# A change to a kernel

A Trainium2 kernel in Tile. Each change is traced through the code before it is run; then its result is given, and at the end why.

## The inputs

From the reference program:

~~~python
kernel_name = 'mk_gnn_resnorm_d1_gnn_r8_23a17b'
~~~

The reference program's inputs, by name, type and shape:

~~~text
x: float32 [12500, 160]
src: int32 [400000]
dst: int32 [400000]
edge_attr_4: float32 [400000, 4]
edge_attr_64: float32 [400000, 64]
node_vec1: float32 [12500, 1]
L0_gnn_lin1_ws: float32 [64, 64]
L0_gnn_lin1_wv: float32 [32, 32]
L0_gnn_fc_w1: float32 [64, 64]
L0_gnn_fc_w2: float32 [64, 224]
L0_gnn_sc_ws: float32 [64, 96]
L0_gnn_sc_wv: float32 [32, 32]
L0_gnn_lin2_ws: float32 [96, 96]
L0_gnn_lin2_wv: float32 [128, 32]
~~~

## The kernel

This version passes the check below.

~~~python
import math
from contextlib import ExitStack
import concourse.bass as bass
import concourse.tile as tile
from concourse import mybir
from concourse.bass import ds
from concourse.masks import make_identity
from concourse._compat import with_exitstack
F32 = mybir.dt.float32
I32 = mybir.dt.int32
I16 = mybir.dt.int16
BF16 = mybir.dt.bfloat16
U8 = mybir.dt.uint8
AF = mybir.ActivationFunctionType
OP = mybir.AluOpType
AX = mybir.AxisListType
ENG = mybir.EngineType
PSUM = bass.MemoryType.PSUM
P = 128
S = 64
V = 32
V3 = 3 * V
D = S + V3
TB = 5
BG = 25
EG = BG * TB * P
BT = 3
EB = BT * P
W = 16
Q = 4
KB = 4
SIDE = KB * BT
CT = 2 * SIDE
AHEAD = 3 * CT
NF = 4
OWN = 900
BATCH = 16
TURNS = "A"
SLOTS = (2,2,2,2)
EARLY = 4
LEAD = 8
MARGIN = 128
LATE = 7
NO = 16
NWT = 224
NPR = 2 * S + 3 * V3
ROWS = 4 * W
CYC = [(i, (i + 1) % 3, (i + 2) % 3) for i in range(3)]
PIECE = {k: n for n, k in enumerate(
    ("w2a", "w2b", "D0", "D1", "D2", "C0", "C1", "C2", "w1a", "w1b", "B0", "B1", "B2"))}
@with_exitstack
def gnn_kernel(
    ctx: ExitStack,
    tc: tile.TileContext,
    x,
    xs_t,
    xv_t,
    attr,
    src,
    dst,
    dst_b,
    ea,
    es_t,
    lin1_ws,
    lin1_wv,
    fc_w1,
    fc_w2,
    sc_ws,
    sc_wv,
    lin2_ws,
    lin2_wv,
    out,
):
    nc = tc.nc
    N = x.shape[0]
    NT = attr.shape[1]
    NP = NT * P
    G = src.shape[0]
    GT = src.shape[2]
    TT = G * GT
    NB = -(-TT // BT)
    RATE = round(N / NB)
    assert NP >= N - 1 + W
    consts = ctx.enter_context(tc.tile_pool(name="consts", bufs=1))
    dram = ctx.enter_context(tc.tile_pool(name="dram", bufs=1, space=bass.MemoryType.DRAM))
    h_tab = dram.tile([N, D], F32, name="h_tab")
    bounds = dram.tile([1, NB], I32, name="bounds")
    of_tile = dram.tile([1, NB * BT], I32, name="of_tile")
    least = dram.tile([1, 1], I32, name="least")
    in_order = ctx.enter_context(ExitStack())
    in_order.enter_context(tc.manual_schedule(
        engines={ENG.PE, ENG.DVE, ENG.Activation, ENG.Pool, ENG.SP}))
    rel = consts.tile([P, TT], I16, name="rel")
    rows = consts.tile([1, NB], I32, name="rows")
    early = consts.tile([1, 1], F32, name="early")
    zero = consts.tile([P, 1], F32, name="zero")
    nc.vector.memset(zero, 0.0)
    ones = consts.tile([1, P], F32, name="ones")
    nc.vector.memset(ones, 1.0)
    again = consts.tile([1, 1], I32, name="again")
    redo = consts.tile([1, 1], I32, name="redo")
    loads = ctx.enter_context(tc.tile_pool(name="loads", bufs=2))
    ends = ctx.enter_context(ExitStack())
    ends_pool = ends.enter_context(tc.tile_pool(name="ends", bufs=1))
    def quads(halves):
        out = []
        for t in range(0, max(halves), 2):
            out.append([(half, u) for half in range(2) for u in range(t, t + 2) if u < halves[half]])
        return out
    chunks = [(c, (SIDE, SIDE)) for c in range(0, TT - CT + 1, CT)]
    left = len(chunks) * CT
    if left < TT:
        assert BT <= TT - left < 2 * BT
        chunks.append((left, (BT, TT - left - BT)))
    def tile_of(c, half, u):
        t0, halves = chunks[c]
        return t0 + half * halves[0] + u
    steps = []
    for c, (_, halves) in enumerate(chunks):
        for i, slots in enumerate(quads(halves)):
            steps.append((c, i, [(tile_of(c, half, u), half, u) for half, u in slots]))
    slot_of = {}
    for _, _, tiles in steps:
        for t, _, _ in tiles:
            slot_of[t] = len(slot_of)
    aheads = {}
    def ahead(t):
        a0 = t // AHEAD * AHEAD
        if a0 not in aheads:
            n = min(AHEAD, TT - a0)
            idx = loads.tile([P, AHEAD], I32, name="idx")
            eat = loads.tile([P, AHEAD, 4], F32, name="eat")
            k = 0
            while k < n:
                g, u = divmod(a0 + k, GT)
                m = min(n - k, GT - u)
                nc.sync.dma_start(idx[:, k:k + m], src[g][:, u:u + m])
                nc.sync.dma_start(eat[:, k:k + m].rearrange("p t k -> p (t k)"),
                                  ea[g].rearrange("p t k -> p (t k)")[:, 4 * u:4 * (u + m)])
                k += m
            aheads[a0] = a0, idx, eat
        return aheads[a0]
    def index(t):
        a0, idx, _ = ahead(t)
        return idx[:, t - a0:t - a0 + 1]
    def by_slots(out, of, n, f):
        m = n // CT
        for u in range(SIDE if m else 0):
            at = u // 2 * 4 + u % 2
            o, i = out[:, at:at + 1], of[:, u:u + 1]
            f(bass.AP(tensor=o.tensor, offset=o.offset,
                      ap=[o.ap[0], [CT * o.ap[1][0], m], [2 * o.ap[1][0], 2], *o.ap[2:]]),
              bass.AP(tensor=i.tensor, offset=i.offset,
                      ap=[i.ap[0], [CT * i.ap[1][0], m], [SIDE * i.ap[1][0], 2], *i.ap[2:]]),
              u // BT, m)
        return m * CT
    def blocks_of(j):
        c, k = divmod(j, KB)
        n = -(-chunks[c][1][0] // BT)
        return 2 * KB * c + k, 2 * KB * c + n + k
    def in_pairs(a):
        return a.rearrange("o (c k h) -> o h c k", k=KB, h=2)
    ess = {}
    def load_chunk(c, queue=nc.sync):
        if c in ess:
            return
        t0, halves = chunks[c]
        es = ess[c] = loads.tile([2 * S, SIDE * P], F32, name="es")
        for half, n in enumerate(halves):
            to = es[half * S:(half + 1) * S]
            e0 = (t0 + half * halves[0]) * P
            queue.dma_start(to[:, :n * P], es_t[:, e0:e0 + n * P])
    ident = consts.tile([P, P], F32, name="ident")
    make_identity(nc, ident)
    iota_i = consts.tile([P, W], I32, name="iota_i")
    nc.gpsimd.iota(iota_i, pattern=[[1, W]], base=0, channel_multiplier=0)
    eps = consts.tile([P, 1], F32, name="eps")
    nc.vector.memset(eps, 1e-5)
    w1 = consts.tile([2 * S, 2 * S], F32, name="w1")
    nc.vector.memset(w1, 0.0)
    w2 = consts.tile([2 * S, NWT], F32, name="w2")
    l2 = consts.tile([P, 11, V3], F32, name="l2")
    nc.vector.memset(l2, 0.0)
    share = ends_pool.tile([1, NB], I32, name="share")
    even = NB // (2 * KB) * 2 * KB
    U = 4
    dt = ends_pool.tile([P, TT], I32, name="dt")
    base_f = ends_pool.tile([1, NB], F32, name="base_f")
    assert N % 4 == 0
    QN = N // 4
    CH = U * P
    starts = list(range(0, QN, CH))
    starts = starts[-1:] + starts[:-1]
    with tc.tile_pool(name="nodes", bufs=len(starts)) as nodes, tc.tile_pool(
        name="nodes_ps", bufs=6, space=PSUM
    ) as nps, tc.tile_pool(name="z_ps", bufs=2, space=PSUM) as zps:
        loaded = []
        def load(c0):
            cn = min(CH, QN - c0)
            xw = nodes.tile([P, 2, 2, CH], F32, name="xw")
            xz = nodes.tile([P, CH], F32, name="xz")
            for k, m in enumerate((xs_t, xv_t)):
                nc.sync.dma_start(xw[:, k, :, :cn],
                                  bass.AP(tensor=m.tensor, offset=m[0:1, c0:c0 + 1].offset,
                                          ap=[[2 * QN, P], [QN, 2], [1, cn]]))
            z = xv_t[2 * V:2 * V + 1, c0:c0 + 1]
            nc.sync.dma_start(xz[:, :cn], bass.AP(tensor=z.tensor, offset=z.offset,
                                                  ap=[[QN, P], [1, cn]]))
            loaded.append((c0, cn, xw, xz))
        load(starts[0])
        def spread(w, ap):
            return bass.AP(tensor=w.tensor, offset=w.offset, ap=[*ap, [1, w.shape[1]]])
        ws = ends_pool.tile([P, S], F32, name="ws")
        nc.scalar.dma_start(ws, spread(lin1_ws, [[S, S], [0, 2]]))
        wv = ends_pool.tile([P, V], F32, name="wv")
        for i in range(2):
            nc.scalar.dma_start(wv[i * S:(i + 1) * S], spread(lin1_wv, [[V, V], [0, 2]]))
        wz = ends_pool.tile([P, V], F32, name="wz")
        nc.scalar.dma_start(wz, spread(lin1_wv, [[V, V], [0, 4]]))
        NQ = -(-QN // P)
        at_k = ends_pool.tile([P, 4, NQ], F32, name="at_k")
        for q in range(4):
            t0, s = divmod(q * QN, P)
            nc.gpsimd.dma_start(at_k[:P - s, q], attr[s:, t0:t0 + NQ])
            if s:
                m = min(NQ, NT - t0 - 1)
                assert m == NQ or P - s >= QN - (NQ - 1) * P
                nc.gpsimd.dma_start(at_k[P - s:, q, :m], attr[:s, t0 + 1:t0 + 1 + m])
        nc.gpsimd.iota(share[:, :even], pattern=[[2 * KB * RATE, even // (2 * KB)], [RATE, KB], [KB * RATE, 2]],
                       base=0, channel_multiplier=0)
        nc.gpsimd.iota(share[:, even:], pattern=[[RATE, NB - even]], base=even * RATE, channel_multiplier=0)
        for c0 in starts[1:3]:
            load(c0)
        nc.scalar.dma_start(dt[0:1], dst[0:1])
        at = consts.tile([P, NT], F32, name="at")
        nc.scalar.dma_start(at, attr)
        for c0 in starts[3:]:
            load(c0)
        at_q = at_k.rearrange("p q b -> p b q")
        l1s = consts.tile([P, 2, S], F32, name="l1s")
        l1v = consts.tile([P, 2, 2, V], F32, name="l1v")
        l1z = consts.tile([P, 4, V], F32, name="l1z")
        halves = ends_pool.tile([P, 2], F32, name="halves")
        sides = ends_pool.tile([P, 2, 2], F32, name="sides")
        quarter = ends_pool.tile([P, 4], F32, name="quarter")
        nc.vector.tensor_reduce(halves, ident.rearrange("p (r h) -> p h r", h=2), AX.X, OP.add)
        nc.vector.tensor_scalar_mul(halves, halves, 1.0 / math.sqrt(S))
        nc.vector.tensor_mul(l1s, ws[:, None, :].to_broadcast([P, 2, S]),
                             halves[:, :, None].to_broadcast([P, 2, S]))
        nc.vector.tensor_reduce(sides, ident.rearrange("p (i r h) -> p h i r", i=2, h=2), AX.X, OP.add)
        nc.vector.tensor_scalar_mul(sides, sides, 1.0 / math.sqrt(V))
        nc.vector.tensor_mul(l1v, wv[:, None, None, :].to_broadcast([P, 2, 2, V]),
                             sides[:, :, :, None].to_broadcast([P, 2, 2, V]))
        nc.vector.tensor_reduce(quarter, ident.rearrange("p (c q) -> p q c", q=4), AX.X, OP.add)
        nc.vector.tensor_scalar_mul(quarter, quarter, 1.0 / math.sqrt(V))
        nc.vector.tensor_mul(l1z, wz[:, None, :].to_broadcast([P, 4, V]),
                             quarter[:, :, None].to_broadcast([P, 4, V]))
        scales = []
        def scale(most):
            for m, by in scales[:most]:
                nc.vector.tensor_scalar_mul(m, m, by)
            del scales[:most]
        def block_diagonal(name, w, n, scale, queue=nc.scalar):
            k = w.shape[0]
            m = consts.tile([n * k, n * k], F32, name=name)
            nc.vector.memset(m, 0.0)
            for i in range(n):
                queue.dma_start(m[i * k:(i + 1) * k, i * k:(i + 1) * k], w)
            if scale != 1.0:
                scales.append((m, scale))
            return m
        index(0)
        raw = ends_pool.tile([2 * S, NWT], F32, name="raw")
        for half in range(2):
            r = slice(half * S, (half + 1) * S)
            nc.sync.dma_start(w1[r, r], fc_w1)
            nc.sync.dma_start(raw[r], fc_w2)
        def bases():
            firsts = dt[0:1, 0:(even - 1) * BT + 1:BT].rearrange("o (c h k) -> o h c k", k=KB, h=2)
            for half in range(2):
                nc.vector.tensor_copy(in_pairs(rows[:, :even])[:, half], firsts[:, half])
            nc.vector.tensor_copy(rows[:, even:], dt[0:1, even * BT:(NB - 1) * BT + 1:BT])
            nc.vector.tensor_copy(base_f, rows)
            nc.vector.tensor_sub(share, rows, share)
            nc.vector.tensor_reduce(early, share, AX.X, OP.min)
            nc.vector.tensor_scalar(early, early, -float(MARGIN), None, op0=OP.is_lt)
        for c0, cn, xw, xz in loaded:
            if c0 == 3 * CH:
                bases()
            ht = nodes.tile([P, U, 4, D], F32, name="ht", bufs=3)
            pz = zps.tile([P, U, 4, V], F32, name="pz")
            b0 = c0 // P
            nb = -(-cn // P)
            blocks = [slice(u * P, min(cn, (u + 1) * P)) for u in range(nb)]
            n = min(cn, P)
            assert all(c.stop - c.start == n for c in blocks)
            for u, c in enumerate(blocks):
                nc.tensor.matmul(pz[:n, u].rearrange("p q c -> p (q c)"), xz[:, c],
                                 l1z.rearrange("p q c -> p (q c)"), start=True, stop=True)
            nc.vector.tensor_mul(
                ht[:n, :nb, :, P:], pz[:n, :nb],
                at_q[:n, b0:b0 + nb, :, None].to_broadcast([n, nb, 4, V]))
            for u, c in enumerate(blocks):
                ps = nps.tile([P, 2, 2, 2, S], F32, name="hp")
                for s in range(2):
                    for k, m in enumerate((l1s.rearrange("p h c -> p (h c)"),
                                           l1v.rearrange("p h i c -> p (h i c)"))):
                        nc.tensor.matmul(ps[:n, :, s, k], xw[:, k, s, c], m, start=True, stop=True)
                nc.vector.tensor_mul(
                    ht[:n, u, :, :P], ps[:n].rearrange("p h s k c -> p (h s) (k c)"),
                    at_q[:n, b0 + u, :, None].to_broadcast([n, 4, P]))
                to = h_tab.rearrange("(q r) d -> r q d", q=4)[c0 + u * P:c0 + u * P + n]
                if n == P:
                    nc.gpsimd.dma_start(to, ht[:, u])
                else:
                    for q in range(4):
                        nc.gpsimd.dma_start(to[:, q], ht[:n, u, q])
    lo_ps = ends.enter_context(tc.tile_pool(name="lo_ps", bufs=1, space=PSUM))
    lo = lo_ps.tile([P, -(-NB // 512) * 512], F32, name="lo")
    for b0 in range(0, NB, 512):
        b1 = min(NB, b0 + 512)
        nc.tensor.matmul(lo[:, b0:b1], ones, base_f[:, b0:b1], start=True, stop=True)
    load_chunk(0, nc.gpsimd)
    nc.gpsimd.dma_start(dt, dst)
    half_at = consts.tile([P, NT], F32, name="half_at")
    nc.vector.tensor_scalar_mul(half_at, at, 0.5)
    iota = consts.tile([P, W], F32, name="iota")
    nc.vector.tensor_copy(iota, iota_i)
    at_c = 0
    for a, b in ((64, 128), (0, 64), (192, 224), (160, 192), (128, 160)):
        nc.vector.tensor_scalar_mul(w2[:, at_c:at_c + b - a], raw[:, a:b], 1.0 / math.sqrt(64))
        at_c += b - a
    scs = consts.tile([S, V3], F32, name="scs")
    nc.sync.dma_start(scs, sc_ws)
    scv = block_diagonal("scv", sc_wv, 3, 1.0 / math.sqrt(V), nc.sync)
    al_s = 0.25 / math.sqrt(96)
    al_v = 0.25 / math.sqrt(128)
    maps = [("s", 0, ("w1a", "w1b"), lin2_ws, 0, 0, al_s)]
    maps += [("v", 0, (f"B{i}",), lin2_wv, S, i * V, al_v) for i in range(3)]
    for i, j, l in CYC:
        maps += [("s", 1 + i, (f"C{i}",), lin2_ws, S, 0, al_s / math.sqrt(3)),
                 ("v", 1 + i, ("w2a", "w2b"), lin2_wv, 0, i * V, al_v),
                 ("v", 1 + i, (f"D{j}",), lin2_wv, S + V, l * V, -al_v / math.sqrt(2)),
                 ("v", 1 + i, (f"D{l}",), lin2_wv, S + V, j * V, al_v / math.sqrt(2))]
    terms = {}
    for to, part, pieces, w, r0, c0, by in maps:
        for k, piece in enumerate(pieces):
            four, at_p = divmod(PIECE[piece], 4)
            if four == 3:
                at_p = 3 - (len(PIECE) - 1) % 4 + at_p
            m = terms.setdefault((to, part, four), len(terms))
            at_r = at_p * V
            r = l2[at_r:at_r + V, m, c0:c0 + w.shape[1]]
            nc.sync.dma_start(r, w[r0 + k * V:r0 + (k + 1) * V])
            scales.append((r, by))
    assert len(terms) == 11
    scales.append((scs, 1.0 / math.sqrt(S)))
    def relative(out, of, b0, m):
        l = lo[:, 2 * b0:2 * b0 + 1]
        nc.vector.tensor_tensor(
            out, of, bass.AP(tensor=l.tensor, offset=l.offset,
                             ap=[l.ap[0], [2 * KB * l.ap[1][0], m], [l.ap[1][0], 2]]), op=OP.subtract)
    for t in range(by_slots(rel, dt, TT, relative), TT):
        nc.vector.tensor_tensor(rel[:, slot_of[t]:slot_of[t] + 1], dt[:, t:t + 1],
                                lo[:, t // BT:t // BT + 1], op=OP.subtract)
    ends.close()
    sums = ctx.enter_context(tc.tile_pool(name="sums", bufs=1))
    acc = sums.tile([V3, 2, NP], F32, name="acc")
    ZP = 16
    assert NP % ZP == 0
    def clear(k):
        c = slice(k * (NP // ZP), (k + 1) * (NP // ZP))
        nc.scalar.copy(acc[:, :, c], zero[:V3, :, None].to_broadcast([V3, 2, NP // ZP]))
    class Banks:
        def __init__(self, pool, name, cols, bufs):
            self.tiles = [pool.tile([P, cols], F32, name=f"{name}{k}") for k in range(bufs)]
            self.next = 0
        def tile(self, shape, dtype, name, tag=None):
            t = self.tiles[self.next]
            self.next = (self.next + 1) % len(self.tiles)
            flat = t[:shape[0], :math.prod(shape[1:])]
            names = "abc"[:len(shape) - 1]
            return flat.rearrange(f"p ({' '.join(names)}) -> p {' '.join(names)}",
                                  **dict(zip(names[1:], shape[2:])))
    def hidden(pool, psum, es, halves, t0, n):
        ph = psum.tile([2 * S, Q * P], F32, name="ph", tag="misc")
        hid = pool.tile([2 * S, Q * P], F32, name="hid")
        ends = [max(0, min(n, m - t0)) for m in halves]
        assert ends[0] >= ends[1]
        for k, c0, c1 in ((2 * S, 0, ends[1]), (S, ends[1], ends[0])):
            if c1 > c0:
                c = slice(c0 * P, c1 * P)
                nc.tensor.matmul(ph[:k, c], w1[:k, :k], es[:k, t0 * P + c0 * P:t0 * P + c1 * P],
                                 start=True, stop=True)
                nc.scalar.activation(hid[:k, c], ph[:k, c], AF.Silu, scale=1.0 / math.sqrt(64))
        return hid
    def gather(pool, idx, behind=None):
        hg = pool.tile([P, Q, D], F32, name="hg")
        for t, i in enumerate(idx):
            got = nc.gpsimd.indirect_dma_start(
                out=hg[:, t, :], out_offset=None, in_=h_tab,
                in_offset=bass.IndirectOffsetOnAxis(ap=i, axis=0))
            if behind and behind.get(t) is not None:
                tc.add_manual_dep(got.ins, behind[t], mybir.DependencyInfo(
                    mybir.DependencyClass.Sync, mybir.DependencyReason.DATA), reason="pace")
        return hg
    own = [n for n in range(OWN + EARLY + 6, len(steps) - 4, OWN) if len(steps[n][2]) == Q]
    by_bytes = h_tab.rearrange("n d -> (n d)").bitcast(U8)
    row_bytes = 4 * D
    def places(pool, n):
        at_bytes = pool.tile([Q, P], I32, name="at_bytes")
        for k, (t, _, _) in enumerate(steps[n][2]):
            g, u = divmod(t, GT)
            with nc.allow_non_contiguous_dma(reason="the indices of one tile"):
                nc.sync.dma_start(at_bytes[k:k + 1], src[g][:, u:u + 1].rearrange("p u -> u p"))
        return at_bytes
    queues = {"S": (ENG.SP, nc.sync), "A": (ENG.Activation, nc.scalar)}
    supply, begun = [], {"S": [], "A": []}
    turn_of = [0]
    all_landed = []
    def rows_of(pool, at_bytes):
        hq = pool.tile([P, Q, D], F32, name="hq")
        landed = tc.alloc_semaphore(f"landed{len(all_landed)}")
        group = f"rows{len(all_landed)}"
        all_landed.append(landed)
        flat_hq = hq.rearrange("p t d -> p (t d)").bitcast(U8)
        left = {(t, p) for t in range(Q) for p in range(P)}
        def batch(t, p0, engine, queue):
            _, values = nc.values_load_multi_w_load_instructions(
                at_bytes[t:t + 1, p0:p0 + BATCH], engines=[engine], min_val=0,
                max_val=(N - 1) * row_bytes,
                skip_runtime_bounds_check_because="every entry of src is the index of a node")
            def one(p, v):
                left.discard((t, p))
                row = queue.dma_start(flat_hq[p:p + 1, t * row_bytes:(t + 1) * row_bytes],
                                      by_bytes[ds(v, row_bytes)][None])
                row.then_inc(landed, 16)
                tc.no_tile_sem_insts.add(row.ins.name)
                tc.add_to_no_dep_group(group, row.ins)
            return [lambda p=p, v=v: one(p, v) for p, v in enumerate(values, p0)]
        def all_there():
            tc.declare_fence(nc.vector.wait_ge(landed, 16 * Q * P).ins, group=group)
            return hq
        return all_there, [lambda engine, queue, t=t, p0=p0: batch(t, p0, engine, queue)
                           for t in range(Q) for p0 in range(0, P, BATCH)], left
    def some_rows(most):
        for _ in range(most):
            who = TURNS[turn_of[0]]
            turn_of[0] = (turn_of[0] + 1) % len(TURNS)
            if not begun[who] and supply:
                begun[who].extend(supply.pop(0)(*queues[who]))
            if begun[who]:
                begun[who].pop(0)()
    weighed, summed = [], []
    def weights(psum, hid, slots):
        pw = psum.tile([P, Q, 256], F32, name="pw")
        for t, (half, c) in sorted(enumerate(slots), key=lambda k: (k[1][1], k[1][0])):
            r = slice(half * S, (half + 1) * S)
            weighed.append(nc.tensor.matmul(pw[:, t, :NWT], hid[r, c * P:(c + 1) * P], w2[r],
                                            start=True, stop=True).ins.name)
        return pw
    def products(pool, pw, hg, n, between=None):
        pr = pool.tile([P, Q, NPR], F32, name="pr", bufs=3)
        full = pr[:, :n, PIECE["w2a"] * V:]
        two = bass.AP(tensor=full.tensor, offset=full.offset,
                      ap=[full.ap[0], full.ap[1], [(PIECE["w1a"] - PIECE["w2a"]) * V, 2], [1, S]])
        nc.vector.tensor_mul(
            two,
            pw[:, :n, :2 * S].rearrange("p t (k c) -> p t k c", k=2),
            hg[:, :n, None, :S].to_broadcast([P, n, 2, S]))
        if between:
            between.pop(0)()
        for k, first in enumerate(("D0", "C0", "B0")):
            first = PIECE[first] * V
            nc.vector.tensor_mul(
                pr[:, :n, first:first + V3].rearrange("p t (i c) -> p t i c", i=3),
                pw[:, :n, None, 2 * S + k * V:2 * S + (k + 1) * V].to_broadcast([P, n, 3, V]),
                hg[:, :n, S:].rearrange("p t (i c) -> p t i c", i=3))
            if between:
                between.pop(0)()
        return pr
    def select(pool, r, e):
        oh = pool.tile([P, W], F32, name="oh")
        nc.vector.tensor_tensor(oh, r.to_broadcast([P, W]), iota, op=OP.is_equal)
        sel = pool.tile([P, 1, 4, W], F32, name="sel1")
        nc.vector.tensor_mul(sel, oh[:, None, None, :].to_broadcast([P, 1, 4, W]),
                             e[:, None, :, None].to_broadcast([P, 1, 4, W]))
        return sel
    sorted_eat = {}
    def by_slot(t):
        a0, _, eat = ahead(t)
        if a0 not in sorted_eat:
            n = min(AHEAD, TT - a0)
            eas = loads.tile([P, AHEAD, 4], F32, name="eas")
            m = n // CT
            for u in range(0, SIDE if m else 0, 2):
                o, i = eas[:, 2 * u:2 * u + 1], eat[:, u:u + 1]
                nc.scalar.copy(
                    bass.AP(tensor=o.tensor, offset=o.offset,
                            ap=[o.ap[0], [4 * CT, m], [4, 2], [8, 2], [1, 4]]),
                    bass.AP(tensor=i.tensor, offset=i.offset,
                            ap=[i.ap[0], [4 * CT, m], [4, 2], [4 * SIDE, 2], [1, 4]]))
            m *= CT
            for k in range(m, n):
                o = slot_of[a0 + k] - a0
                nc.scalar.copy(eas[:, o], eat[:, k])
            sorted_eat[a0] = eas
        return sorted_eat[a0]
    def one_hot(tiles, pw):
        n = len(tiles)
        t0 = slot_of[tiles[0][0]]
        oh = pw[:, :n, NWT:NWT + W]
        nc.vector.tensor_tensor(oh, rel[:, t0:t0 + n, None].to_broadcast([P, n, W]),
                                iota[:, None, :].to_broadcast([P, n, W]), op=OP.is_equal)
        return oh
    def select_quad(pool, tiles, oh):
        n = len(tiles)
        u = slot_of[tiles[0][0]] % AHEAD
        sel = pool.tile([P, Q, 4, W], F32, name="sel", bufs=3)
        nc.vector.tensor_mul(
            sel[:, :n], oh[:, :, None, :].to_broadcast([P, n, 4, W]),
            by_slot(tiles[0][0])[:, u:u + n, :, None].to_broadcast([P, n, 4, W]))
        return sel
    def add_tile(pa, half, sel, t, pr, start, stop):
        summed.append(nc.tensor.matmul(pa[half * ROWS:(half + 1) * ROWS, :NPR],
                                       sel[:, t].rearrange("p k w -> p (k w)"), pr,
                                       start=start, stop=stop).ins.name)
    def turned(psum, sa, tt, b, n):
        pt = psum.tile([P, 512], F32, name="pt", tag="misc")
        k = n * ROWS
        for four in range(4):
            c = min(four * P, NPR - P)
            nc.tensor.transpose(pt[:, four * P:four * P + k], sa[:k, c:c + P], ident[:k, :k])
        by = pt.rearrange("c (f b k n) -> c f k b n", f=4, b=2, k=4)
        nc.scalar.copy(tt[:, :6, b:b + n].rearrange("c (f k) b n -> c f k b n", f=2),
                       by[:, :2, 1:, :n])
        nc.scalar.copy(tt[:, 6:, b:b + n], by[:, 2:, 0, :n])
    def second(pool, psum, tt, nb):
        po = psum.tile([V3, 2, NO, W], F32, name="po", tag="misc")
        for k, to in enumerate("sv"):
            of = [key for key in terms if key[0] == to]
            for n, (_, part, four) in enumerate(of):
                assert part and four < 2 or not part and four >= 2
                r = slice(P - V if four == 3 else 0, P)
                a = tt[r, four * 3 + part - 1 if part else 4 + four]
                nc.tensor.matmul(po[:, k, :nb], l2[r, terms[to, part, four]], a[:, :nb],
                                 start=(n == 0), stop=(n == len(of) - 1))
        os = pool.tile([V3, 2, NO, W], F32, name="os", bufs=1)
        nc.scalar.copy(os[:, :, :nb], po[:, :, :nb])
        return os
    def add(base, os, b):
        window = acc[:, :, ds(base, W)]
        nc.vector.tensor_add(window, window, os[:, :, b])
    def finish(fin, psum, t0, nt, p, most=NF):
        whole = nt if p == P else nt - 1
        xt = fin.tile([P, most, D], F32, name="xt", bufs=2)
        held = []
        if whole < nt:
            nc.vector.memset(xt[:, whole], 0.0)
        parts = [(slice(t0 * P, (t0 + whole) * P), slice(0, whole), P)] if whole else []
        if whole < nt:
            parts.append((slice((t0 + whole) * P, (t0 + whole) * P + p), slice(whole, nt), p))
        for nodes_of, k, n in parts:
            nc.sync.dma_start(xt[:n, k], x[nodes_of, :].rearrange("(t p) d -> p t d", p=n))
        def turn(k):
            if not held:
                held.extend(fin.tile([P, most, *shape], F32, name=name) for name, shape in (
                    ("g", [V3]), ("y", [D]), ("st", [6]), ("mv", [2]), ("rs", [])))
            g, y = held[:2]
            c = (t0 + k) * P
            pp = psum.tile([P, 512], F32, name="pp", tag="misc")
            for m in range(2):
                nc.tensor.transpose(pp[:, m * V3:(m + 1) * V3], acc[:, m, c:c + P], ident[:V3, :V3])
            half = half_at[:, t0 + k:t0 + k + 1]
            nc.scalar.activation(g[:, k], pp[:, :V3], AF.Tanh, scale=half)
            pg = pp[:, 2 * V3:2 * V3 + D]
            def gate():
                nc.vector.scalar_tensor_tensor(pg[:, :S], g[:, k, :S], 1.0, pp[:, :S],
                                               op0=OP.add, op1=OP.mult)
                nc.vector.scalar_tensor_tensor(
                    pg[:, S:].rearrange("p (c i) -> p i c", i=3),
                    g[:, k, None, S:].to_broadcast([P, 3, V]), 1.0,
                    pp[:, V3:2 * V3].rearrange("p (i c) -> p i c", i=3),
                    op0=OP.add, op1=OP.mult)
                nc.vector.scalar_tensor_tensor(y[:, k], pg, half, xt[:, k],
                                               op0=OP.mult, op1=OP.add)
            return gate
        def moments():
            _, y, st, mv, _ = held
            for k in range(nt):
                nc.vector.bn_stats(st[:, k], y[:, k])
            for k in range(nt):
                nc.vector.bn_aggr(mv[:, k], st[:, k])
        def root():
            mv, rs = held[3:]
            nc.scalar.activation(rs[:, :nt], mv[:, :nt, 1], AF.Sqrt, bias=eps)
        def norm():
            _, y, _, mv, rs = held
            nc.vector.reciprocal(rs[:, :nt], rs[:, :nt])
            for k in range(nt):
                nc.vector.tensor_scalar(y[:, k], y[:, k], mv[:, k, 0:1], rs[:, k:k + 1],
                                        op0=OP.subtract, op1=OP.mult)
            for nodes_of, k, n in parts:
                nc.sync.dma_start(out[nodes_of, :].rearrange("(t p) d -> p t d", p=n), y[:n, k])
        return [lambda k=k: turn(k) for k in range(nt)] + [
            moments, root, norm]
    tiles_of_nodes = -(-N // P)
    LAST = NF
    jobs = [(t, min(NF, tiles_of_nodes - LAST - t), P)
            for t in range(0, tiles_of_nodes - LAST, NF)]
    last_job = (tiles_of_nodes - LAST, LAST, N - (tiles_of_nodes - 1) * P)
    with tc.tile_pool(
        name="fin", bufs=1
    ) as fin, tc.tile_pool(
        name="mine", bufs=2
    ) as mine, tc.tile_pool(
        name="late", bufs=2
    ) as late, tc.tile_pool(name="edge", bufs=2) as edge, tc.tile_pool(
        name="deep", bufs=5
    ) as deep, tc.tile_pool(name="banks", bufs=1, space=PSUM) as banks:
        pw_ps = Banks(banks, "pw", Q * 256, 2)
        pa_ps = Banks(banks, "pa", 512, 2)
        misc_ps = Banks(banks, "misc", 512, 2)
        hids = {}
        def farthest(pool):
            far = pool.tile([P, 2], F32, name="far", bufs=1)
            def of(k, op):
                nc.vector.tensor_reduce(far[:, k:k + 1], rel, AX.X, op)
            def both():
                nc.vector.tensor_scalar(far[:, 0:1], far[:, 0:1], -float(W - 1), None, op0=OP.add)
                nc.vector.tensor_scalar(far[:, 1:2], far[:, 1:2], -1.0, None, op0=OP.mult)
                nc.vector.tensor_tensor(far[:, 0:1], far[:, 0:1], far[:, 1:2], op=OP.max)
                pf = misc_ps.tile([1, P], F32, name="pf", tag="misc")
                nc.tensor.transpose(pf, far[:, 0:1], ident)
                out = pool.tile([1, 1], F32, name="out_of", bufs=1)
                nc.vector.tensor_reduce(out, pf, AX.X, OP.max)
                nc.vector.tensor_scalar(again, out, 0.0, float(G), op0=OP.is_gt, op1=OP.mult)
                nc.vector.tensor_scalar(out, out, 0.0, None, op0=OP.is_gt)
                nc.vector.tensor_tensor(redo, early, out, op=OP.max)
            return {20: lambda: of(0, OP.max), 22: lambda: of(1, OP.min), 24: both}
        def fetch(n):
            if n < len(steps):
                c, i, tiles = steps[n]
                if i == 0:
                    load_chunk(c)
                for t, _, _ in tiles:
                    ahead(t)
        at_of, hq_of, left_of = {}, {}, {}
        def fetch_rows(n):
            for m in own:
                if n == max(1, m - OWN - EARLY - 8):
                    at_of[m] = places(mine, m)
                if n == m - OWN - EARLY - 4:
                    nc.vector.tensor_scalar_mul(at_of[m], at_of[m], float(row_bytes))
                if n == m - OWN - EARLY - 1:
                    hq_of[m], jobs, left_of[m] = rows_of(mine, at_of[m])
                    supply.extend(jobs)
                assert n != m - EARLY - 2 or not left_of[m]
            some_rows(SLOTS[0])
        def hide(n):
            if n >= len(steps):
                return
            c, i, _ = steps[n]
            if i % 2:
                return
            load_chunk(c)
            hids[c, i // 2] = hidden(edge, misc_ps, ess[c], chunks[c][1], 2 * i, 4)
        CHN = 500
        def self_connection(c0):
            cn = min(CHN, N - c0)
            xs = loads.tile([S, CHN], F32, name="xs2", bufs=1)
            nc.sync.dma_start(xs[:, :cn], xs_t[:, c0:c0 + cn])
            xv = loads.tile([V3, CHN], F32, name="xv2", bufs=1)
            nc.sync.dma_start(xv[:, :cn], xv_t[:, c0:c0 + cn])
            def part(k, w, t):
                p = misc_ps.tile([V3, CHN], F32, name="psc", tag="misc")
                nc.tensor.matmul(p[:, :cn], w, t[:, :cn], start=True, stop=True)
                return lambda: nc.vector.tensor_add(acc[:, k, c0:c0 + cn], acc[:, k, c0:c0 + cn],
                                                    p[:, :cn])
            return [lambda: part(0, scs, xs), lambda: part(1, scv, xv)]
        pas = {}
        tts = {}
        turns = []
        maps_due, turns_due, adds = [], [], []
        def due(queue, n):
            out = []
            while queue and queue[0][0] <= n:
                out.append(queue.pop(0)[1:])
            return out
        def close(j, n):
            sa = late.tile([P, NPR], F32, name="sa")
            nc.scalar.copy(sa, pas.pop(j)[:, :NPR])
            turns_due.append((n + (1 if n + LATE >= len(steps) else 2), j, sa))
        def turn_blocks(n, j, sa):
            if not turns:
                tts[0] = late.tile([P, 8, NO, W], F32, name="tt", bufs=1)
            turned(misc_ps, sa, tts[0], len(turns), 2)
            turns.extend((2 * j, 2 * j + 1))
            if len(turns) == NO or NB - 2 * j - 2 in (30, 20, 10, 4, 0):
                done = list(turns)
                turns.clear()
                maps_due.append((n + 1, done))
        def output(n, blocks):
            while adds:
                for a in add_up(adds[0][0]):
                    add(*a)
            os = second(late, misc_ps, tts[0], len(blocks))
            at_base = {}
            run = sorted(blocks)
            while run:
                m = 1
                while m < len(run) and run[m] == run[0] + m:
                    m += 1
                _, values = nc.values_load_multi_w_load_instructions(
                    rows[0:1, run[0]:run[0] + m], engines=[ENG.DVE], min_val=0, max_val=N - 1,
                    skip_runtime_bounds_check_because="every entry of dst is the index of a node")
                at_base.update(zip(run[:m], values))
                run = run[m:]
            soon = n + LATE >= len(steps)
            adds.extend((n + (1 if soon else 2), b, os, k, at_base[b]) for k, b in enumerate(blocks))
        assert NB % 2 == 0
        ended = set()
        def sum_up(n, tiles, pr, sel):
            for slot, (t, half, u) in sorted(enumerate(tiles), key=lambda k: (k[1][2], k[1][1])):
                k, m = divmod(u, BT)
                j = t // CT * KB + k
                b = blocks_of(j)[half]
                assert b == t // BT
                if j not in pas and m == 0:
                    pas[j] = pa_ps.tile([P, 512], F32, name="pa")
                stop = m == BT - 1 or t == TT - 1
                add_tile(pas[j], half, sel, slot, pr[:, slot], start=(m == 0), stop=stop)
                if stop:
                    ended.add(b)
                    if set(blocks_of(j)) <= ended:
                        close(j, n)
        def add_up(n):
            if not adds or adds[0][0] > n:
                return []
            _, b, os, k, base = adds.pop(0)
            waiting.discard(blocks_of(b // 2)[b % 2])
            return [(base, os, k)]
        waiting = set(range(NB))
        to_do = list(jobs)
        turning, doing = [], []
        def begin():
            if to_do and not turning and not doing:
                t, nt, p = to_do[0]
                end = (t + nt - 1) * P + p
                if not waiting or min(waiting) * RATE >= end + MARGIN:
                    job = finish(fin, misc_ps, *to_do.pop(0))
                    turning.extend(job[:nt])
                    doing.extend(job[nt:])
        with in_order:
            fetch(0)
            hide(0)
            waits = []
            weighed_by, summed_by = {}, {}
            pieces = list(range(0, N, CHN))
            products_due = []
            checks = farthest(late)
            for n, (c, i, tiles) in enumerate(steps):
                if 2 <= n < 2 + ZP // 2:
                    for k in range(2):
                        clear(2 * (n - 2) + k)
                if 1 <= n < 10:
                    scale(3)
                if n in checks:
                    checks[n]()
                if n == 2:
                    fetch(n + 4)
                fetch(n + LEAD)
                fetch_rows(n)
                hg = hq_of.pop(n) if n in own else gather(
                    deep, [index(t) for t, _, _ in tiles], {2: weighed_by.get(n - 2)})
                pw = weights(pw_ps, hids[c, i // 2], [(half, u - i // 2 * 4) for _, half, u in tiles])
                weighed_by[n] = weighed[-1]
                rest = turning.pop(0)() if turning else None
                step_on = not rest and doing.pop(0) if doing and not turning and not rest else None
                ready = []
                def first(n=n):
                    if rest:
                        rest()
                    ready.extend(add_up(n))
                if n + 3 >= len(steps):
                    while ready or adds and adds[0][0] <= n:
                        ready.extend(add_up(n))
                        add(*ready.pop(0))
                oh = one_hot(tiles, pw)
                sel = select_quad(edge, tiles, oh) if n + 2 >= len(steps) else None
                if n in own:
                    hg = hg()
                pr = products(edge, pw, hg, len(tiles), [first, lambda n=n: ready.extend(add_up(n))])
                if not sel:
                    sel = select_quad(edge, tiles, oh)
                for a in ready:
                    add(*a)
                if step_on:
                    step_on()
                begin()
                some_rows(SLOTS[1])
                waits.append((tiles, pr, sel))
                if n + 1 == len(steps):
                    for blocks, in due(maps_due, n):
                        output(n, blocks)
                    for j, sa in due(turns_due, n):
                        turn_blocks(n, j, sa)
                while len(waits) > (2 if n + 4 < len(steps) else 1):
                    sum_up(n, *waits.pop(0))
                if n >= 2:
                    summed_by[n - 2] = summed[-1]
                some_rows(SLOTS[2])
                hide(n + 2)
                for blocks, in due(maps_due, n):
                    output(n, blocks)
                for j, sa in due(turns_due, n):
                    turn_blocks(n, j, sa)
                if products_due:
                    products_due.pop(0)()()
                some_rows(SLOTS[3])
                if n % 30 == 13 and pieces:
                    products_due.extend([lambda: (lambda: None)] * 3 + self_connection(pieces.pop(0)))
            assert not pieces and not products_due and not scales
            assert not supply and not any(begun.values())
            nc.gpsimd.drain()
            last_steps = finish(fin, misc_ps, *last_job, most=LAST)
            n = len(steps)
            while waits:
                sum_up(n, *waits.pop(0))
            while turns_due or maps_due:
                n += 1
                for blocks, in due(maps_due, n):
                    output(n, blocks)
                for j, sa in due(turns_due, n):
                    turn_blocks(n, j, sa)
            assert len(adds) <= NO
            n += 2
            while adds:
                for a in add_up(n) + add_up(n):
                    add(*a)
            while turning or doing or to_do:
                begin()
                for f in turning:
                    f()()
                for f in doing:
                    f()
                turning.clear()
                doing.clear()
            for f in last_steps[:LAST]:
                f()()
            for f in last_steps[LAST:]:
                f()
        n_redo = nc.values_load(redo[0:1, 0:1], min_val=0, max_val=1)
        with tc.For_i(0, n_redo, 1):
            n_again = nc.values_load(again[0:1, 0:1], min_val=0, max_val=G)
            for half in range(2):
                nc.sync.dma_start(
                    bounds[:, :even].rearrange("o (c h k) -> o h c k", k=KB, h=2)[:, half],
                    in_pairs(rows[:, :even])[:, half])
            nc.sync.dma_start(bounds[:, even:], rows[:, even:])
            for t in range(BT):
                nc.sync.dma_start(of_tile[0].rearrange("(b t) -> b t", t=BT)[:, t:t + 1],
                                  bounds[0, :, None])
            with tc.For_i(0, n_again, 1) as g, tc.For_i(0, GT, 1) as k:
                t = g * GT + k
                idx = loads.tile([P, 1], I32, name="idx1", bufs=1)
                nc.sync.dma_start(idx, src[ds(g, 1), :, ds(k, 1)].rearrange("o p t -> p (o t)"))
                eat = loads.tile([P, 4], F32, name="eat1", bufs=1)
                nc.sync.dma_start(eat, ea[ds(g, 1), :, ds(k, 1)].rearrange("o p t k -> p (o t k)"))
                base0 = loads.tile([P, 1], I32, name="base1", bufs=1)
                nc.sync.dma_start(base0, of_tile[0:1, ds(t, 1)].to_broadcast([P, 1]))
                to = loads.tile([P, 1], I32, name="to1", bufs=1)
                nc.sync.dma_start(to, dst[:, ds(t, 1)])
                line = loads.tile([1, P], I32, name="line1", bufs=1)
                with nc.allow_non_contiguous_dma(reason="one tile's destinations"):
                    nc.sync.dma_start(line, dst[:, ds(t, 1)].rearrange("p o -> o p"))
                ends = loads.tile([1, 2], I32, name="ends1", bufs=1)
                for k, op in enumerate((OP.min, OP.max)):
                    nc.vector.tensor_reduce(ends[:, k:k + 1], line, AX.X, op)
                nc.sync.dma_start(least, ends[:, 0:1])
                low = loads.tile([P, 1], I32, name="low1", bufs=1)
                nc.sync.dma_start(low, least.to_broadcast([P, 1]))
                es = loads.tile([2 * S, SIDE * P], F32, name="es")
                nc.sync.dma_start(es[:S, :P], es_t[:, ds(t * P, P)])
                hid = hidden(edge, misc_ps, es, (1, 0), 0, 1)
                hg = gather(deep, [idx])
                pr = products(edge, weights(pw_ps, hid, [(0, 0)]), hg, 1)
                r = edge.tile([P, 1], F32, name="r", bufs=1)
                had = edge.tile([P, 2], F32, name="had", bufs=1)
                nc.vector.tensor_tensor(r, to, base0, op=OP.subtract)
                nc.vector.tensor_scalar(had[:, 0:1], r, 0.0, None, op0=OP.is_ge)
                nc.vector.tensor_scalar(had[:, 1:2], r, float(W), float(2 * NP), op0=OP.is_lt,
                                        op1=OP.mult)
                nc.vector.tensor_mul(had[:, 0:1], had[:, 0:1], had[:, 1:2])
                nc.vector.tensor_tensor(r, to, low, op=OP.subtract)
                nc.vector.tensor_add(r, r, had[:, 0:1])
                first = nc.values_load(ends[0:1, 0:1], min_val=0, max_val=N - 1)
                last = nc.values_load(ends[0:1, 1:2], min_val=0, max_val=N - 1)
                with tc.For_i(first, last + 1, W) as base:
                    base = nc.s_assert_within(
                        base, 0, N - 1, skip_runtime_bounds_check_because="it is at most `last`")
                    pa = pa_ps.tile([P, 512], F32, name="pa")
                    sel = select(late, r, eat)
                    add_tile(pa, 0, sel, 0, pr[:, 0], start=True, stop=True)
                    sa = late.tile([P, NPR], F32, name="sa")
                    nc.scalar.copy(sa[:ROWS], pa[:ROWS, :NPR])
                    tt = late.tile([P, 8, NO, W], F32, name="tt", bufs=1)
                    turned(misc_ps, sa, tt, 0, 1)
                    add(base, second(late, misc_ps, tt, 1), 0)
                    nc.vector.tensor_scalar_add(r, r, -float(W))
            for pool, job, most in [(fin, job, NF) for job in jobs] + [(fin, last_job, LAST)]:
                job_steps = finish(pool, misc_ps, *job, most=most)
                for f in job_steps[:job[1]]:
                    f()()
                for f in job_steps[job[1]:]:
                    f()
_WEIGHTS = ["lin1_ws", "lin1_wv", "fc_w1", "fc_w2", "sc_ws", "sc_wv", "lin2_ws", "lin2_wv"]
def kernel(**inputs):
    import numpy as _np
    import concourse.bacc as _bacc
    import concourse.tile as _tile
    from concourse import mybir as _mybir
    from concourse.bass_utils import run_bass_kernel_spmd as _run
    def given(name):
        return _np.asarray(inputs[name])
    x, src, dst = given("x"), given("src"), given("dst")
    n, e = x.shape[0], src.shape[0]
    nt = -(-(n - 1 + W) // P)
    attr = _np.zeros(nt * P, x.dtype)
    attr[:n] = given("node_vec1")[:, 0]
    tiles = BG * TB
    laid = {
        "x": x,
        "xs_t": x[:, :S].T,
        "xv_t": x[:, S:].reshape(n, V, 3).transpose(2, 1, 0).reshape(V3, n),
        "attr": attr.reshape(nt, P).T,
        "src": src.reshape(-1, tiles, P).transpose(0, 2, 1),
        "dst": dst.reshape(-1, P).T,
        "dst_b": dst.reshape(-1, EG),
        "ea": given("edge_attr_4").reshape(-1, tiles, P, 4).transpose(0, 2, 1, 3),
        "es_t": given("edge_attr_64").T,
        **{k: given(f"L0_gnn_{k}") for k in _WEIGHTS},
    }
    nc = _bacc.Bacc("TRN2", target_bir_lowering=False, num_devices=1)
    arrays, args = {}, []
    for name, a in laid.items():
        a = _np.ascontiguousarray(a)
        arrays[f"in_{name}_dram"] = a
        args.append(nc.dram_tensor(f"in_{name}_dram", a.shape, _mybir.dt.from_np(a.dtype),
                                   kind="ExternalInput").ap())
    args.append(nc.dram_tensor("out_0_dram", x.shape, F32, kind="ExternalOutput").ap())
    with _tile.TileContext(nc) as tc:
        gnn_kernel(tc, *args)
    r = _run(nc, [arrays], core_ids=[0])
    return r.results[0]["out_0_dram"]
~~~

## The check

Each version is built for the chip and then run in the instruction-level simulator with its race detector on. The run must end, and the outputs must be finite and agree with the reference within bounds. A version can fail by a data race, a semaphore race, a deadlock, NaN or inf, wrong values, a read of memory that it has not written, or a refusal by the build. The simulator fills memory that was never written with NaN and refuses most reads of bytes that still belong to an earlier tile. Tile gives a tile its slot at its first write; tiles of one tag take their slots in the order in which the code first writes them, while other ready work may be reordered; a deadlock over slots is found when the kernel is built.

## Change 1, to the kernel above

~~~diff
--- before.py
+++ after.py
@@ -31,7 +31,7 @@
 KB = 4
 SIDE = KB * BT
 CT = 2 * SIDE
-AHEAD = 3 * CT
+AHEAD = 2 * CT
 NF = 4
 OWN = 900
 BATCH = 16
@@ -95,13 +95,13 @@
     early = consts.tile([1, 1], F32, name="early")
     zero = consts.tile([P, 1], F32, name="zero")
     nc.vector.memset(zero, 0.0)
-    ones = consts.tile([1, P], F32, name="ones")
-    nc.vector.memset(ones, 1.0)
     again = consts.tile([1, 1], I32, name="again")
     redo = consts.tile([1, 1], I32, name="redo")
     loads = ctx.enter_context(tc.tile_pool(name="loads", bufs=2))
     ends = ctx.enter_context(ExitStack())
     ends_pool = ends.enter_context(tc.tile_pool(name="ends", bufs=1))
+    ones = ends_pool.tile([1, P], F32, name="ones")
+    nc.vector.memset(ones, 1.0)
     def quads(halves):
         out = []
         for t in range(0, max(halves), 2):
@@ -232,7 +232,7 @@
         for c0 in starts[1:3]:
             load(c0)
         nc.scalar.dma_start(dt[0:1], dst[0:1])
-        at = consts.tile([P, NT], F32, name="at")
+        at = ends_pool.tile([P, NT], F32, name="at")
         nc.scalar.dma_start(at, attr)
         for c0 in starts[3:]:
             load(c0)
@@ -384,7 +384,7 @@
                                   **dict(zip(names[1:], shape[2:])))
     def hidden(pool, psum, es, halves, t0, n):
         ph = psum.tile([2 * S, Q * P], F32, name="ph", tag="misc")
-        hid = pool.tile([2 * S, Q * P], F32, name="hid")
+        hid = pool.tile([2 * S, Q * P], F32, name="hid", bufs=3)
         ends = [max(0, min(n, m - t0)) for m in halves]
         assert ends[0] >= ends[1]
         for k, c0, c1 in ((2 * S, 0, ends[1]), (S, ends[1], ends[0])):
@@ -665,7 +665,7 @@
                 return
             load_chunk(c)
             hids[c, i // 2] = hidden(edge, misc_ps, ess[c], chunks[c][1], 2 * i, 4)
-        CHN = 500
+        CHN = 250
         def self_connection(c0):
             cn = min(CHN, N - c0)
             xs = loads.tile([S, CHN], F32, name="xs2", bufs=1)
@@ -693,13 +693,13 @@
             turns_due.append((n + (1 if n + LATE >= len(steps) else 2), j, sa))
         def turn_blocks(n, j, sa):
             if not turns:
-                tts[0] = late.tile([P, 8, NO, W], F32, name="tt", bufs=1)
+                tts[0] = late.tile([P, 8, NO, W], F32, name="tt", bufs=2)
             turned(misc_ps, sa, tts[0], len(turns), 2)
             turns.extend((2 * j, 2 * j + 1))
             if len(turns) == NO or NB - 2 * j - 2 in (30, 20, 10, 4, 0):
                 done = list(turns)
                 turns.clear()
-                maps_due.append((n + 1, done))
+                maps_due.append((n + (1 if n + LATE >= len(steps) else 3), done))
         def output(n, blocks):
             while adds:
                 for a in add_up(adds[0][0]):
@@ -754,6 +754,7 @@
         with in_order:
             fetch(0)
             hide(0)
+            hide(2)
             waits = []
             weighed_by, summed_by = {}, {}
             pieces = list(range(0, N, CHN))
@@ -810,7 +811,7 @@
                 if n >= 2:
                     summed_by[n - 2] = summed[-1]
                 some_rows(SLOTS[2])
-                hide(n + 2)
+                hide(n + 4)
                 for blocks, in due(maps_due, n):
                     output(n, blocks)
                 for j, sa in due(turns_due, n):
@@ -818,7 +819,7 @@
                 if products_due:
                     products_due.pop(0)()()
                 some_rows(SLOTS[3])
-                if n % 30 == 13 and pieces:
+                if n % 15 == 13 and pieces:
                     products_due.extend([lambda: (lambda: None)] * 3 + self_connection(pieces.pop(0)))
             assert not pieces and not products_due and not scales
             assert not supply and not any(begun.values())
@@ -904,7 +905,7 @@
                     add_tile(pa, 0, sel, 0, pr[:, 0], start=True, stop=True)
                     sa = late.tile([P, NPR], F32, name="sa")
                     nc.scalar.copy(sa[:ROWS], pa[:ROWS, :NPR])
-                    tt = late.tile([P, 8, NO, W], F32, name="tt", bufs=1)
+                    tt = late.tile([P, 8, NO, W], F32, name="tt", bufs=2)
                     turned(misc_ps, sa, tt, 0, 1)
                     add(base, second(late, misc_ps, tt, 1), 0)
                     nc.vector.tensor_scalar_add(r, r, -float(W))
~~~

### Trace

1. The diff, in order.
 - `AHEAD` 3*CT to 2*CT (72 to 48 tiles): tags idx, eat, eas in `loads`, two slots each.
 - `ones` and `at` move from `consts` to `ends_pool`, which closes at `ends.close()`.
 - `hid` in `edge`: 2 to 3 slots.
 - `CHN` 500 to 250: xs2, xv2, psc, `pieces`; trigger `n % 30 == 13` becomes `n % 15 == 13`.
 - `tt` in `late`: 1 to 2 slots, at both sites (main loop and rescue loop).
 - `maps_due` delay: n+1 becomes n+3, except near the end.
 - `hide(2)` added before the loop; `hide(n + 2)` becomes `hide(n + 4)`.

2. `AHEAD`. SIDE = 4*3 = 12 and CT = 24. `quads((12, 12))` gives 6 steps a chunk, so a 48-tile window spans 12 steps. `fetch(n + LEAD)` with LEAD = 8 first touches window 1 at n = 4 and window 2 at n = 16. Does window 2 take slot 0 while window 0 is still read? Window 0's indices are read by gathers of steps 0 to 11, and its `eat` by the ACT copies made when `by_slot` is first called for it, in step 0. All precede n = 16. `eas` for window 2 is first written at step 24, after the selects of steps 0 to 11. Two slots suffice.
 In `by_slot` the count `m = n // CT` becomes 2. The pattern `[4 * CT, m]` then covers two chunks of 96 floats, 192 in all, which is 48*4. `u = slot_of[...] % AHEAD` stays inside the window because 48 is a multiple of CT, so slot order never crosses windows. A short last window takes the `for k in range(m, n)` branch. This closes.

3. `ones` and `at` in `ends_pool`. The readers of `ones` are the `lo` matmuls. The reader of `at` is `nc.vector.tensor_scalar_mul(half_at, at, 0.5)`. Both stand before `ends.close()`; `finish` uses only `half_at`. `ones` is written by a memset before use, and `at` by `nc.scalar.dma_start(at, attr)`. Closed.

4. `hid`. At the end of step 0 `hide(4)` runs. Tiles live then: hid for steps 0-1 (step 1 still has to read it), for 2-3, and the new one for 4-5: three, which is the slot count. At n = 2 `hide(6)` takes the slot of steps 0-1, whose weights matmuls were issued in steps 0 and 1. Every even step is covered: 0 and 2 by the prelude, 4 onward by the loop.
 Is `es` ready for `hide(6)` at n = 2? `if n == 2: fetch(n + 4)` loads chunk 1 in that same step, earlier. Chunk 2 is loaded at n = 4 (`fetch(12)`) into chunk 0's slot; chunk 0's last hide is `hide(4)` at n = 0. For chunk c the load falls at n = 6c-8 and the last hide of chunk c-2 at n = 6c-12. No wait points forward.
 Each `hidden` fills and drains its misc bank before returning, and no hide stands between a `turn` and its `gate`, so rotating the two misc banks is undisturbed.

5. `CHN`. Each call pushes five entries, one popped per step, against 15 steps between calls; xs2 and xv2 are read at +4 and +5, so a single slot is free by +15. Both the piece size and its period halve, so nodes per step stay equal. For the first `finish` job (nodes 0 to 511), piece 2 (500 to 749) is triggered at n = 43 and added by n = 48, the same step at which the former piece 1 finished. The start of that job waits on `min(waiting) * RATE >= end + MARGIN`, which later outputs only delay. `assert not pieces` needs N and the step count: the number of pieces doubles while trigger steps also double, so it stays in proportion.

6. Space. Growth is 2048 B (hid) plus 8192 B (tt: 8*16*16*4). Savings: two slots of 96 + 384 + 384 B (idx, eat, eas) = 1728 B, about 2000 B for xs2 and xv2, 512 B for `ones`, plus `at`. Net growth is under 6 KiB a partition. The total needs N; it is not formed here.

7. The delay of `output`. The question: does `output` still find the tile that holds its blocks? `maps_due.append((..., done))` stores a step and the block list only. `output` runs `second(late, misc_ps, tts[0], len(blocks))`, taking whatever `tts[0]` is at the time of the call. `turn_blocks` replaces it: `if not turns: tts[0] = late.tile(...)`.
 Step counts follow. `waits` holds two entries, so step s is summed at n = s+2. A pair closes when tile u = 3k+2 of both halves is summed: u = 2 in quad 1, u = 5 in quad 2, u = 8 in quad 4, u = 11 in quad 5. `close` sets `turns_due` to n+2, so the turn runs at s+4.
 - Chunk 0 (steps 0-5): turns at 5, 6, 8, 9.
 - Chunk 1 (steps 6-11): turns at 11, 12, 14, 15.
 - Chunk 2 (steps 12-17): turns at 17, 18, 20, 21.
 Each turn adds two blocks. At n = 15 `len(turns) == NO` holds (8 pairs, 16 blocks); `turns.clear()` runs and `maps_due` gets n+3 = 18. The formerly due step was 16, before 17.

8. At n = 17 the first pair of chunk 2 is turned. `turns` is empty, so `tts[0]` becomes the second tt tile, in the second slot. `turned(misc_ps, sa, tts[0], 0, 2)` writes only `tt[:, :6, b:b + n]` and `tt[:, 6:, b:b + n]` with b = 0, n = 2: block columns 0 and 1 of 16.
 At n = 18 `due(maps_due, n)` comes before `due(turns_due, n)`, so pair 1 of chunk 2 is not turned yet. `output(18, done)` has 16 blocks and uses the second tile. `second` reads `a[:, :nb]` with nb = 16 as the moving operand. Columns 2 to 15 of that tile have no writer before this read.
 Could the `soon` branch or an early flush save it? `n + LATE >= len(steps)` concerns only the last steps, and the values (30, 20, 10, 4, 0) only the last groups. Could the second slot hold the right data? The first group lives in the first tile, which nothing copies. The finding stands, with at least three full chunks, which `n % 30 == 13` with several pieces already implies.

9. What the read meets. The second slot is used here for the first time. It lies in a pool opened after `ends` and `nodes` were released, so its bytes are either virgin (NaN fill) or left from an earlier tile of those pools, which the simulator refuses. Both are reads of memory this tile never wrote. Had the read been let through, the matmul would carry NaN through `os` into `acc`. Tile orders what was written, but it cannot supply a missing write.

10. Rescue loop. Its `tt` is allocated and passed straight to `turned` and `second` with one block, so that site is sound.

11. Weighing. Windows, hid rotation, the moved tiles and the smaller pieces close. The certain fault, met on every schedule at step 18, is `output` reading the replaced `tts[0]` with 14 of 16 block columns unwritten. The forecast is a refused read of unwritten or stale bytes; a NaN report is the nearest alternative.

Verdict before the run: it reads memory that it has not written, or goes out of bounds (chance of passing: 3 in 100).

### Result

The version read memory that it had not written, or went out of bounds.

~~~text
RuntimeError: Attempt to read data for sbuf tensor tt_1209 (id: 152) accessed memory that's partially uninitialized
~~~

## Trying a fix

Steps 7 and 8 of the trace found this fault. The message's `tt_1209` is the second `tt` tile, with only 2 of its 16 block columns written when `second` reads 16. The repair must hand `output` the tile in which its own blocks were turned.

~~~diff
--- before.py
+++ after.py
@@ -700,10 +700,11 @@
                 done = list(turns)
                 turns.clear()
-                maps_due.append((n + (1 if n + LATE >= len(steps) else 3), done))
-        def output(n, blocks):
+                maps_due.append((n + (1 if n + LATE >= len(steps) else 3), (tts[0], done)))
+        def output(n, group):
+            tt, blocks = group
             while adds:
                 for a in add_up(adds[0][0]):
                     add(*a)
-            os = second(late, misc_ps, tts[0], len(blocks))
+            os = second(late, misc_ps, tt, len(blocks))
             at_base = {}
             run = sorted(blocks)
~~~

Each queued group now carries its own tile, so `output(18, ...)` reads 16 written columns. The first slot is next written at step 29. Even after a group of one pair, two turns lie three steps apart and `maps_due` is served before `turns_due`, so two slots suffice. No space is added. What remains is a fault hidden behind step 18, such as the pace of the smaller pieces against `finish`. Chance of passing: 91 in 100.

The patched version passed the check.

The run confirms the cure: the completed group now travels with its tile, and the two slots, the longer delay and the smaller pieces all stay. It adds no wait and gives up no part of the change. "The first slot is next written at step 29" holds only if no flush value cuts a group short before then. The patched version was not run on a chip.

## Why change 1 failed

The rule is the code's own: `output` looked up `tts[0]` when it ran, not when the group was completed. The passing kernel did so too, but its output was due at step 16, before the replacement at 17. On hardware the output would be wrong: by the code, the wrong blocks and leftover bytes would be mapped into `acc` (not run).

The trace in hindsight. The forecast was right. Steps 7 and 8 decided it; the turn times 5, 6, 8, 9, then 11, 12, 14, 15, then 17, and the 14 unwritten columns recount correctly.

Step 8 leans on "`n % 30 == 13` with several pieces", a line the change replaced by `n % 15 == 13`. Its bound of three full chunks is also too low for the read of 16 blocks at step 18: exactly three give 18 steps, or 20 with a short last chunk, and a flush value then cuts the first group short. The flush values (30, 20, 10, 4, 0) leave the first group whole until n = 15 only if NB is at least 46.

Step 9 says "the matmul would carry NaN"; by its own other branch, leftover bytes, the values could be finite. The result settles that a read of a `tt` tile was refused as partially uninitialized; the message gives neither the step nor the number of columns, nor does it say that `tt_1209` is the second tile; those come from the code. The space total, left open in step 6, stopped neither this build nor that of the patched version.

To carry over. When a change delays work that reads a shared name such as `tts[0]`, check whether the name is rebound before the new due step; a second slot keeps the old tile but does not make the reader use it.
